# A change to a kernel

A Trainium2 kernel in Tile for eight cores. Each change is traced through the code before it is run; then its result is given, and at the end why.

## The inputs

From the reference program:

~~~python
kernel_name = 'mk_adj_preln_d1_adj_r2_a637f5'
_drawn_inputs = setup_float32
def setup_float32(seed: int=0):
    np.random.seed(seed)
    _w = jnp.asarray
    def _rec_inputs():
        import jax
        import jax.numpy as jnp
        _gk = jax.random.key(0)
        x = -0.0005207 + 1.001 * jax.random.normal(jax.random.fold_in(_gk, 1), (4096, 256), jnp.float32)
        _a = jax.random.bernoulli(jax.random.fold_in(_gk, 2), 0.00390625, (4096, 4096))
        _af = _a.astype(jnp.float32)
        adj = _af
        return (x, adj)
    x, adj = _rec_inputs()
    def _L0_gnn_setup():
        import jax, jax.numpy as jnp
        import numpy as np
        N = 2048
        INPUT_DIM = 256
        KEY_DIM = 64
        OUT_DIM = 256
        N_HEADS = 8
        IDENTITY_BIAS = 0.01
        MASK_VAL = 1e+16
        def _xavier(key, shape, gain=np.sqrt(2.0)):
            std = gain * np.sqrt(2.0 / (shape[-2] + shape[-1]))
            return jax.random.normal(key, shape, dtype=jnp.float32) * np.float32(std)
        key = jax.random.key(0)
        kx, ka, kk, kq, kv, ko = jax.random.split(key, 6)
        node_matrix = jax.random.normal(kx, (N, INPUT_DIM), dtype=jnp.float32)
        adjacency_matrix = jax.random.bernoulli(ka, 0.01, (N, N)).astype(jnp.float32)
        Wks = _xavier(kk, (N_HEADS, INPUT_DIM, KEY_DIM))
        Wqs = _xavier(kq, (N_HEADS, INPUT_DIM, KEY_DIM))
        Wvs = _xavier(kv, (N_HEADS, INPUT_DIM, KEY_DIM))
        Wo = _xavier(ko, (N_HEADS, KEY_DIM, OUT_DIM))
        return {'node_matrix': node_matrix, 'adjacency_matrix': adjacency_matrix, 'Wks': Wks, 'Wqs': Wqs, 'Wvs': Wvs, 'Wo': Wo}
    _L0_gnn_all = _L0_gnn_setup()
    _L0_gnn_in = {k: v for k, v in _L0_gnn_all.items() if k in ('Wks', 'Wqs', 'Wvs', 'Wo')}
    del _L0_gnn_all
    return {'x': x, 'adj': adj, 'L0_gnn_Wks': _L0_gnn_in['Wks'], 'L0_gnn_Wqs': _L0_gnn_in['Wqs'], 'L0_gnn_Wvs': _L0_gnn_in['Wvs'], 'L0_gnn_Wo': _L0_gnn_in['Wo']}
def setup_float32(seed=0):
    import zlib
    import numpy as np
    out = dict(_drawn_inputs(seed))
    spreads = {}
    factors = {}
    for name, (base, spread) in spreads.items():
        noise = np.random.default_rng([zlib.crc32(name.encode()), seed]).standard_normal(out[name].shape)
        drawn = base * np.exp(spread * noise) if base else spread * noise
        out[name] = jnp.asarray(drawn.astype(out[name].dtype))
    for name, factor in factors.items():
        out[name] = (out[name] * factor).astype(out[name].dtype)
    return out
def setup_inputs():
    return {k: jnp.asarray(v).astype(jnp.bfloat16) for k, v in setup_float32(0).items()}
~~~

## The kernel

This version passes the check below.

~~~python
from contextlib import ExitStack
import concourse.bass as bass
import concourse.tile as tile
from concourse import mybir
from concourse.masks import make_identity
BF = mybir.dt.bfloat16
F32 = mybir.dt.float32
ACTF = mybir.ActivationFunctionType
ALU = mybir.AluOpType
AX = mybir.AxisListType
H, D, KD, NQ, NK = 8, 256, 64, 512, 4096
NS = 8
VW = 129
EXP001 = 1.0100501670841680
PBUFS = 9
def input_shard_spec():
    rows = (("core_a", "core_b", "hbm"), None)
    return {"x": rows, "adj": rows}
def kernel(tc, ins, outs):
    with ExitStack() as ctx:
        body(tc, ins, outs, ctx)
def body(tc, ins, outs, ctx):
    nc = tc.nc
    x, adj = ins["x"], ins["adj"]
    wk, wq, wv, wo = (ins["L0_gnn_" + n] for n in ("Wks", "Wqs", "Wvs", "Wo"))
    out = outs[0]
    groups = [list(range(8))]
    const = ctx.enter_context(tc.tile_pool(name="const", bufs=1))
    work = ctx.enter_context(tc.tile_pool(name="work", bufs=2))
    stage = ctx.enter_context(tc.tile_pool(name="stage", bufs=6))
    ppool = ctx.enter_context(tc.tile_pool(name="p", bufs=PBUFS))
    spsum = ctx.enter_context(tc.tile_pool(name="s", bufs=2, space=bass.MemoryType.PSUM))
    opsum = ctx.enter_context(tc.tile_pool(name="o", bufs=2, space=bass.MemoryType.PSUM))
    ctx.enter_context(tc.manual_schedule())
    def after(a, b, reason):
        tc.add_manual_dep(a.ins, b.ins.name,
                          mybir.DependencyInfo(mybir.DependencyClass.Sync, mybir.DependencyReason.DATA),
                          reason=reason)
    x_sb = const.tile([128, 4, D], BF, name="x_sb")
    nc.sync.dma_start(out=x_sb[:], in_=x[:, :].rearrange("(t p) d -> p t d", p=128))
    wk_sb = const.tile([128, H, 2, KD], BF, name="wk_sb")
    wq_sb = const.tile([128, H, 2, KD], BF, name="wq_sb")
    wv_sb = const.tile([128, H, 2, KD], BF, name="wv_sb")
    for w_sb, w in ((wk_sb, wk), (wv_sb, wv), (wq_sb, wq)):
        nc.sync.dma_start(out=w_sb[:].rearrange("p h c k -> p h (c k)"),
                          in_=w[:, :, :].rearrange("h (p c) k -> p h (c k)", c=2))
    adjn, adj_dma = [], []
    def load_adj(b):
        a = stage.tile([128, 4, NQ], BF, name=f"adjn{b}", tag="stage")
        adj_dma.append(nc.sync.dma_start(
            out=a[:], in_=adj[:, b * NQ:(b + 1) * NQ].rearrange("(t p) c -> p t c", p=128)))
        adjn.append(a)
    load_adj(0)
    load_adj(1)
    epst = const.tile([128, 1], F32, name="epst")
    nc.vector.memset(epst[:], 1e-5)
    warm = const.tile([128, 1], F32, name="warm")
    nc.scalar.activation(out=warm[:], in_=epst[:], func=ACTF.Sqrt)
    ident = const.tile([128, 128], BF, name="ident")
    make_identity(nc, ident[:])
    eye = const.tile([128, 128], BF, name="eye")
    nc.gpsimd.tensor_scalar(out=eye[:], in0=ident[:], scalar1=EXP001, scalar2=0.0, op0=ALU.mult, op1=ALU.add)
    onehot = const.tile([128, 16], F32, name="onehot")
    nc.gpsimd.memset(onehot[:], 0.0)
    nc.gpsimd.memset(onehot[:, 7:8], 1.0)
    mine = const.tile([128, NS], F32, name="mine")
    pid = nc.vector.partition_id()
    nc.vector.tensor_copy(out=mine[:], in_=onehot[:, bass.ds(7 - pid, NS)])
    k_loc = [const.tile([128, 512], BF, name=f"kl{g}") for g in range(4)]
    v_loc = [const.tile([128, 4, VW], BF, name=f"vl{g}") for g in range(4)]
    k_all = [const.tile([128, NS, 512], BF, name=f"ka{g}") for g in range(4)]
    v_all = [const.tile([128, NS, 4 * VW], BF, name=f"va{g}") for g in range(4)]
    for g in range(4):
        nc.gpsimd.memset(v_loc[g][:, :, 64:65], 1.0)
    stats = const.tile([128, 4, 6], F32, name="stats")
    mv = const.tile([128, 4, 2], F32, name="mv")
    rstd = const.tile([128, 4], F32, name="rstd")
    nmr = const.tile([128, 4], F32, name="nmr")
    h_sb = const.tile([128, 4, D], BF, name="h_sb")
    for t in range(4):
        nc.vector.bn_stats(out=stats[:, t], in_=x_sb[:, t])
    for t in range(4):
        nc.vector.bn_aggr(out=mv[:, t], in_=stats[:, t])
    nc.scalar.activation(out=rstd[:], in_=mv[:, :, 1], func=ACTF.Sqrt, bias=epst[:])
    nc.vector.reciprocal(out=rstd[:], in_=rstd[:])
    nc.vector.scalar_tensor_tensor(out=nmr[:], in0=mv[:, :, 0], scalar=-1.0, in1=rstd[:], op0=ALU.mult, op1=ALU.mult)
    hT = const.tile([128, 2, NQ], BF, name="hT")
    tp = spsum.tile([128, 2, NQ], BF, name="tp", tag="s")
    for t in (0, 2, 1, 3):
        if t < 2:
            nc.vector.tensor_scalar(out=h_sb[:, t], in0=x_sb[:, t], scalar1=mv[:, t, 0:1], scalar2=rstd[:, t:t + 1],
                                    op0=ALU.subtract, op1=ALU.mult)
        else:
            nc.scalar.activation(out=h_sb[:, t], in_=x_sb[:, t], func=ACTF.Identity, scale=rstd[:, t:t + 1],
                                 bias=nmr[:, t:t + 1])
        hv = h_sb[:, t].rearrange("p (d c) -> p c d", c=2)
        for c in range(2):
            nc.tensor.transpose(tp[:, c, t * 128:(t + 1) * 128], hv[:, c], ident[:])
    nc.vector.tensor_scalar_max(out=hT[:, 0], in0=tp[:, 0], scalar1=0.0)
    nc.scalar.activation(out=hT[:, 1], in_=tp[:, 1], func=ACTF.Relu)
    nc.scalar.activation(out=warm[:], in_=epst[:], func=ACTF.Exp)
    qT = const.tile([128, H, NQ], BF, name="qT")
    def copy(eng, out, in_):
        return nc.scalar.copy(out=out, in_=in_) if eng is nc.scalar else eng.tensor_copy(out=out, in_=in_)
    def k_pair(g, eng):
        ps = opsum.tile([128, 2, 256], F32, name="kps", tag="o")
        for hh in range(2):
            for c in range(2):
                for par in range(2):
                    rhs = hT[:, c].rearrange("p (j r i) -> p r j i", j=2, r=2)[:, par]
                    nc.tensor.matmul(ps[par * 64:(par + 1) * 64, hh], lhsT=wk_sb[:, 2 * g + hh, c], rhs=rhs,
                                     start=(c == 0), stop=(c == 1))
        return copy(eng, k_loc[g][:], ps[:].rearrange("p h k -> p (h k)"))
    def v_pair(g, eng):
        ps = opsum.tile([128, 4, 2, 64], F32, name="vps", tag="o")
        for l in range(4):
            for c in range(2):
                nc.tensor.matmul(ps[:, l], lhsT=hT[:, c, l * 128:(l + 1) * 128],
                                 rhs=wv_sb[:, 2 * g:2 * g + 2, c], start=(c == 0), stop=(c == 1))
        o = v_loc[g][:]
        copy(eng, o[:, :, 0:64], ps[:, :, 0])
        return copy(eng, o[:, :, 65:129], ps[:, :, 1])
    def q_head(h, eng):
        ps = opsum.tile([128, NQ], F32, name="qps", tag="o")
        for c in range(2):
            for par in range(2):
                nc.tensor.matmul(ps[par * 64:(par + 1) * 64], lhsT=wq_sb[:, h, c], rhs=hT[:, c],
                                 start=(c == 0), stop=(c == 1))
        if eng is nc.scalar:
            nc.scalar.mul(out=qT[:, h], in_=ps[:], mul=KD ** -0.5)
        else:
            nc.vector.tensor_scalar_mul(out=qT[:, h], in0=ps[:], scalar1=KD ** -0.5)
    mT = const.tile([128, 32 * NQ + NQ], BF, name="mT")
    def mask(s):
        ps = spsum.tile([128, 4, NQ], BF, name="mps", tag="s")
        for l in range(4):
            for t in range(4):
                nc.tensor.transpose(ps[:, l, t * 128:(t + 1) * 128],
                                    adjn[s][:, t, l * 128:(l + 1) * 128], ident[:])
        nc.vector.tensor_copy(out=mT[:, s * 2048:(s + 1) * 2048], in_=ps[:].rearrange("p l q -> p (l q)"))
        dg = mT[:, s * 2048:s * 2048 + 2560].rearrange("p (l q) -> p l q", l=4)[:, :, 0:128]
        nc.vector.scalar_tensor_tensor(out=dg, in0=eye[:].unsqueeze(1).broadcast_to([128, 4, 128]),
                                       scalar=mine[:, s:s + 1], in1=dg, op0=ALU.mult, op1=ALU.max)
    def send(dst, src, sem):
        n = cc.remote_dma_broadcast_einops(dst[:], src, remote_sem=cc.sems[sem], repeat="R p f -> S p R f")
        cc.wait_inc(cc.sems[sem], n, acquire=[dst[:]])
        return cc.last_trigger
    def send_k(g):
        return send(k_all[g], k_loc[g][:], g)
    def send_v(g):
        return send(v_all[g], v_loc[g][:].rearrange("p l k -> p (l k)"), 4 + g)
    wo_sb = const.tile([128, 4, D], BF, name="wo_sb")
    cctx = tc.collective(replica_groups=groups, shared_outs=[t[:] for t in k_all + v_all], sems=8)
    cc = cctx.__enter__()
    k_pair(0, nc.vector)
    t0 = send_k(0)
    v_pair(0, nc.scalar)
    send_v(0)
    for b in range(2, 8):
        load_adj(b)
        after(adj_dma[b], t0, "queue behind the first exchange")
    nc.sync.dma_start(out=wo_sb[:], in_=wo[:, :, :].rearrange("(g h) k o -> (h k) g o", h=2))
    q_head(0, nc.vector)
    q_head(1, nc.scalar)
    mask(0)
    k_pair(1, nc.scalar)
    v_pair(1, nc.scalar)
    mask(1)
    k_pair(2, nc.scalar)
    v_pair(2, nc.scalar)
    k_pair(3, nc.scalar)
    v_pair(3, nc.scalar)
    for h in range(2, H):
        q_head(h, nc.scalar if h < 4 else nc.vector)
    units = [(h, 0, 4, [[kt] for kt in range(a, min(a + 3, 32))]) for h in range(H - 1) for a in range(0, 32, 3)]
    banks = [[8 * e + 2 * i + par for i in range(4)] for e in range(4) for par in range(2)]
    units += [(H - 1, t, t + 1, banks[a:a + 3]) for t in range(4) for a in range(0, 8, 3)]
    onat = [const.tile([128, 4, 128], BF, name=f"onat{g}") for g in range(4)]
    on = [const.tile([128, NQ], BF, name=f"on{g}") for g in range(4)]
    acc = const.tile([128, 4, D], F32, name="acc")
    fin = const.tile([128, 4, D], BF, name="fin")
    o_ps, s_of, p_of = {}, {}, {}
    def qk(n):
        h, t0, t1, bk = units[n]
        g, w = h // 2, (t1 - t0) * 128
        ps = spsum.tile([128, 1536], F32, name="sps", tag="s")
        for i in range(len(bk[0])):
            for k, kts in enumerate(bk):
                s, l = divmod(kts[i], 4)
                par, j = l % 2, l // 2
                r = slice(par * 64, par * 64 + 64)
                c0 = (h % 2) * 256 + j * 128
                nc.tensor.matmul(ps[:, k * 512 + i * w:k * 512 + (i + 1) * w], lhsT=k_all[g][r, s, c0:c0 + 128],
                                 rhs=qT[r, h, t0 * 128:t1 * 128], start=True, stop=True)
        s_of[n] = ps
    def ex(n):
        m = len(units[n][3]) * 512
        p = ppool.tile([128, 1536], BF, name="pt", tag="p")
        nc.scalar.activation(out=p[:, :m], in_=s_of.pop(n)[:, :m], func=ACTF.Exp)
        p_of[n] = p
    def mul(n, eng):
        h, t0, t1, bk = units[n]
        p = p_of[n]
        if t1 - t0 == 4:
            a, m = bk[0][0], len(bk) * 512
            eng.tensor_tensor(out=p[:, :m], in0=p[:, :m], in1=mT[:, a * NQ:a * NQ + m], op=ALU.mult)
            return
        mk = mT[:, :32 * NQ].rearrange("p (e i r q) -> p e r i q", e=4, i=4, r=2)
        for k, kts in enumerate(bk):
            pf = p[:, k * 512:k * 512 + 512].rearrange("p (i q) -> p i q", i=4)
            eng.tensor_tensor(out=pf, in0=pf, in1=mk[:, kts[0] // 8, kts[0] % 2, :, t0 * 128:t1 * 128], op=ALU.mult)
    def pv(n):
        h, t0, t1, bk = units[n]
        g, w = h // 2, (t1 - t0) * 128
        first, last = bk[0][0] == 0, bk[-1][-1] == 31
        if first:
            o_ps[h, t0] = opsum.tile([128, NQ], F32, name="ops", tag="o")
        o = o_ps[h, t0]
        p = p_of.pop(n)
        mms = [(k, i, kt, t) for k, kts in enumerate(bk) for i, kt in enumerate(kts) for t in range(t1 - t0)]
        for k, i, kt, t in mms:
            s, l = divmod(kt, 4)
            c0, q0 = l * VW + (h % 2) * 64, k * 512 + i * w + t * 128
            nc.tensor.matmul(o[:, t * 65:t * 65 + 65], lhsT=p[:, q0:q0 + 128], rhs=v_all[g][:, s, c0:c0 + 65],
                             start=first and (k, i, kt, t) == mms[0], stop=last and (k, i, kt, t) == mms[-1])
        if last:
            norm(h, t0, t1)
        return last
    def norm(h, t0, t1):
        n = t1 - t0
        o = o_ps[h, t0][:, :n * 65].rearrange("p (t k) -> p t k", k=65)
        sc, vc = (64, 0) if h % 2 == 0 else (0, 1)
        rc = work.tile([128, 4], F32, name="rc")
        nc.vector.reciprocal(out=rc[:, :n], in_=o[:, :, sc])
        nc.vector.tensor_tensor(out=onat[h // 2][:, t0:t1, (h % 2) * 64:(h % 2) * 64 + 64], in0=o[:, :, vc:vc + 64],
                                in1=rc[:, :n].unsqueeze(2).broadcast_to([128, n, 64]), op=ALU.mult)
    def flip(h, t0, t1):
        g, n = h // 2, t1 - t0
        ps = o_ps[h, t0][:].bitcast(BF)
        for t in range(t0, t1):
            nc.tensor.transpose(ps[:, (t - t0) * 128:(t - t0 + 1) * 128], onat[g][:, t], ident[:])
        nc.vector.tensor_copy(out=on[g][:, t0 * 128:t1 * 128], in_=ps[:, :n * 128])
    def proj(g0, g1, t0, t1, key, base, dst):
        n = t1 - t0
        ps = o_ps[key][:].rearrange("p (t d) -> p t d", d=D)[:, 2 - n:]
        for t in range(t0, t1):
            for g in range(g0, g1):
                nc.tensor.matmul(ps[:, t - t0], lhsT=on[g][:, t * 128:(t + 1) * 128], rhs=wo_sb[:, g],
                                 start=(g == g0), stop=(g == g1 - 1))
        nc.vector.tensor_add(out=dst[:, t0:t1], in0=ps, in1=base[:, t0:t1])
    extra = {}
    def at(i, f, *a):
        extra.setdefault(i, []).append((f, a))
    for s in range(2, 8):
        at((s - 2) * 1 + 1, mask, s)
    for g in range(1, 4):
        at(11 * (g - 1) + 2, send_k, g)
        at(11 * (g - 1) + 2, send_v, g)
    N = len(units)
    im = ip = 0
    for i in range(N + 12):
        if i < N:
            if i == 0:
                qk(0)
            if i + 1 < N:
                qk(i + 1)
            ex(i)
        for f, a in extra.get(i, []):
            f(*a)
        mlag, plag = (2, 6) if i < 11 else (0, 5) if i < 22 else (0, 3)
        while im <= min(i - mlag, N - 1):
            mul(im, nc.gpsimd if im % 7 == 3 and im < N - 6 else nc.vector)
            im += 1
        while ip <= min(i - plag, N - 1):
            h, q0, q1, _ = units[ip]
            if pv(ip):
                if h == 7:
                    at(i + 1, flip, h, q0, q1)
                    at(i + 1, proj, 3, 4, q0, q1, (h, q0), acc, fin)
                elif h % 2 == 1:
                    at(i + 2, flip, h, 0, 4)
                if h == 5:
                    at(i + 4, proj, 0, 3, 0, 2, (5, 0), x_sb, acc)
                    at(i + 6, proj, 0, 3, 2, 4, (5, 0), x_sb, acc)
            ip += 1
    cctx.__exit__(None, None, None)
    every = [stage.tile([128, NS, D], BF, name=f"every{i}", tag="stage") for i in range(4)]
    ov = out[:, :].rearrange("(r t p) d -> p r t d", r=8, p=128)
    with tc.collective(replica_groups=groups, shared_outs=[e[:] for e in every], sems=4) as cc:
        for t in range(4):
            cc.remote_dma_broadcast_einops(every[t][:], fin[:, t], remote_sem=cc.sems[t], repeat="R p f -> S p R f")
        for t in range(4):
            cc.wait_inc(cc.sems[t], 16, acquire=[every[t][:]])
    for t in range(4):
        nc.sync.dma_start(out=ov[:, :, t], in_=every[t][:])
~~~

## The check

Each version is built for the chip and then run in the instruction-level simulator with its race detector on. The run must end, and the outputs must be finite and agree with the reference within bounds. A version can fail by a data race, a semaphore race, a deadlock, NaN or inf, wrong values, a read of memory that it has not written, or a refusal by the build. The simulator fills memory that was never written with NaN and refuses most reads of bytes that still belong to an earlier tile. Tile gives a tile its slot at its first write; tiles of one tag take their slots in the order in which the code first writes them, while other ready work may be reordered; a deadlock over slots is found when the kernel is built. The race detector takes semaphore waits and drains, with what follows from them, as order. Queue order serves between TensorE's matmuls and transposes, except in the row-tile case below; on another engine it does not order a compute instruction's write after an earlier compute instruction's read, whatever the distance. It also counts as data races, when nothing orders them, two engines on one PSUM bank and 32-partition quadrant, reads included; two matmuls from different row tiles of one tiling mode into one bank and quadrant; and two Pool instructions in which different Q7 cores both read or both write the same 16 partitions, the cores being counted from each operand's start partition. A wait on an engine's compute instruction covers its earlier compute instructions. Most reads of SBUF or PSUM bytes last written under another tensor's name are refused, padding included.

## Change 1, to the kernel above

~~~diff
--- before.py
+++ after.py
@@ -12,7 +12,7 @@
 NS = 8
 VW = 129
 EXP001 = 1.0100501670841680
-PBUFS = 9
+PBUFS = 8
 def input_shard_spec():
     rows = (("core_a", "core_b", "hbm"), None)
     return {"x": rows, "adj": rows}
@@ -41,34 +41,37 @@
     wk_sb = const.tile([128, H, 2, KD], BF, name="wk_sb")
     wq_sb = const.tile([128, H, 2, KD], BF, name="wq_sb")
     wv_sb = const.tile([128, H, 2, KD], BF, name="wv_sb")
-    for w_sb, w in ((wk_sb, wk), (wv_sb, wv), (wq_sb, wq)):
-        nc.sync.dma_start(out=w_sb[:].rearrange("p h c k -> p h (c k)"),
-                          in_=w[:, :, :].rearrange("h (p c) k -> p h (c k)", c=2))
+    def load_w(h0, h1):
+        for w_sb, w in ((wk_sb, wk), (wv_sb, wv), (wq_sb, wq)):
+            nc.sync.dma_start(out=w_sb[:, h0:h1].rearrange("p h c k -> p h (c k)"),
+                              in_=w[h0:h1].rearrange("h (p c) k -> p h (c k)", c=2))
+    load_w(0, 2)
     adjn, adj_dma = [], []
     def load_adj(b):
-        a = stage.tile([128, 4, NQ], BF, name=f"adjn{b}", tag="stage")
+        a = stage.tile([128, 5, NQ], BF, name=f"adjn{b}", tag="stage")
         adj_dma.append(nc.sync.dma_start(
-            out=a[:], in_=adj[:, b * NQ:(b + 1) * NQ].rearrange("(t p) c -> p t c", p=128)))
+            out=a[:, 0:4], in_=adj[:, b * NQ:(b + 1) * NQ].rearrange("(t p) c -> p t c", p=128)))
         adjn.append(a)
-    load_adj(0)
-    load_adj(1)
+    for b in range(3):
+        load_adj(b)
     epst = const.tile([128, 1], F32, name="epst")
     nc.vector.memset(epst[:], 1e-5)
     warm = const.tile([128, 1], F32, name="warm")
     nc.scalar.activation(out=warm[:], in_=epst[:], func=ACTF.Sqrt)
     ident = const.tile([128, 128], BF, name="ident")
     make_identity(nc, ident[:])
-    eye = const.tile([128, 128], BF, name="eye")
-    nc.gpsimd.tensor_scalar(out=eye[:], in0=ident[:], scalar1=EXP001, scalar2=0.0, op0=ALU.mult, op1=ALU.add)
     onehot = const.tile([128, 16], F32, name="onehot")
     nc.gpsimd.memset(onehot[:], 0.0)
     nc.gpsimd.memset(onehot[:, 7:8], 1.0)
     mine = const.tile([128, NS], F32, name="mine")
-    pid = nc.vector.partition_id()
-    nc.vector.tensor_copy(out=mine[:], in_=onehot[:, bass.ds(7 - pid, NS)])
+    pid = nc.gpsimd.partition_id()
+    nc.gpsimd.tensor_copy(out=mine[:], in_=onehot[:, bass.ds(7 - pid, NS)])
+    mineg = const.tile([128, NS], F32, name="mineg")
+    nc.gpsimd.tensor_scalar(out=mineg[:], in0=mine[:], scalar1=-1.0, scalar2=0.0, op0=ALU.mult, op1=ALU.add)
     k_loc = [const.tile([128, 512], BF, name=f"kl{g}") for g in range(4)]
     v_loc = [const.tile([128, 4, VW], BF, name=f"vl{g}") for g in range(4)]
-    k_all = [const.tile([128, NS, 512], BF, name=f"ka{g}") for g in range(4)]
+    k_all = [const.tile([128, NS, 512], BF, name=f"ka{g}") for g in range(1, 4)]
+    k_head = [const.tile([128, NS, 256], BF, name=f"kh{h}") for h in range(2)]
     v_all = [const.tile([128, NS, 4 * VW], BF, name=f"va{g}") for g in range(4)]
     for g in range(4):
         nc.gpsimd.memset(v_loc[g][:, :, 64:65], 1.0)
@@ -86,8 +89,8 @@
     nc.vector.scalar_tensor_tensor(out=nmr[:], in0=mv[:, :, 0], scalar=-1.0, in1=rstd[:], op0=ALU.mult, op1=ALU.mult)
     hT = const.tile([128, 2, NQ], BF, name="hT")
     tp = spsum.tile([128, 2, NQ], BF, name="tp", tag="s")
-    for t in (0, 2, 1, 3):
-        if t < 2:
+    for t in (0, 3, 1, 2):
+        if t < 3:
             nc.vector.tensor_scalar(out=h_sb[:, t], in0=x_sb[:, t], scalar1=mv[:, t, 0:1], scalar2=rstd[:, t:t + 1],
                                     op0=ALU.subtract, op1=ALU.mult)
         else:
@@ -110,7 +113,11 @@
                     rhs = hT[:, c].rearrange("p (j r i) -> p r j i", j=2, r=2)[:, par]
                     nc.tensor.matmul(ps[par * 64:(par + 1) * 64, hh], lhsT=wk_sb[:, 2 * g + hh, c], rhs=rhs,
                                      start=(c == 0), stop=(c == 1))
-        return copy(eng, k_loc[g][:], ps[:].rearrange("p h k -> p (h k)"))
+        if g == 0:
+            copy(nc.vector, k_loc[0][:, 0:256], ps[:, 0])
+            copy(nc.scalar, k_loc[0][:, 256:512], ps[:, 1])
+        else:
+            copy(eng, k_loc[g][:], ps[:].rearrange("p h k -> p (h k)"))
     def v_pair(g, eng):
         ps = opsum.tile([128, 4, 2, 64], F32, name="vps", tag="o")
         for l in range(4):
@@ -131,47 +138,57 @@
         else:
             nc.vector.tensor_scalar_mul(out=qT[:, h], in0=ps[:], scalar1=KD ** -0.5)
     mT = const.tile([128, 32 * NQ + NQ], BF, name="mT")
-    def mask(s):
-        ps = spsum.tile([128, 4, NQ], BF, name="mps", tag="s")
-        for l in range(4):
+    def diag(s):
+        dm = work.tile([128, 128], BF, name="dm")
+        nd = work.tile([128, 128], BF, name="nd")
+        nc.gpsimd.tensor_scalar(out=dm[:], in0=ident[:], scalar1=mine[:, s:s + 1], scalar2=EXP001,
+                                op0=ALU.mult, op1=ALU.mult)
+        nc.gpsimd.tensor_scalar(out=nd[:], in0=ident[:], scalar1=mineg[:, s:s + 1], scalar2=1.0,
+                                op0=ALU.mult, op1=ALU.add)
+        v = dgv(adjn[s])
+        for c, op in ((nd, ALU.mult), (dm, ALU.add)):
+            nc.gpsimd.tensor_tensor(out=v, in0=v, in1=c[:].unsqueeze(1).broadcast_to([128, 4, 128]), op=op)
+    def dgv(a):
+        return a[:, 0:5].rearrange("p t c -> p (t c)")[:, 0:2560].rearrange("p (t c) -> p t c", t=4)[:, :, 0:128]
+    nmask = [0]
+    def mask(s, half):
+        nmask[0] += 1
+        ps = opsum.tile([128, 2, NQ], BF, name="mps", tag="o")
+        for l in range(2):
             for t in range(4):
-                nc.tensor.transpose(ps[:, l, t * 128:(t + 1) * 128],
-                                    adjn[s][:, t, l * 128:(l + 1) * 128], ident[:])
-        nc.vector.tensor_copy(out=mT[:, s * 2048:(s + 1) * 2048], in_=ps[:].rearrange("p l q -> p (l q)"))
-        dg = mT[:, s * 2048:s * 2048 + 2560].rearrange("p (l q) -> p l q", l=4)[:, :, 0:128]
-        nc.vector.scalar_tensor_tensor(out=dg, in0=eye[:].unsqueeze(1).broadcast_to([128, 4, 128]),
-                                       scalar=mine[:, s:s + 1], in1=dg, op0=ALU.mult, op1=ALU.max)
+                k0 = (2 * half + l) * 128
+                nc.tensor.transpose(ps[:, l, t * 128:(t + 1) * 128], adjn[s][:, t, k0:k0 + 128], ident[:])
+        o = s * 2048 + half * 1024
+        nc.vector.tensor_copy(out=mT[:, o:o + 1024], in_=ps[:].rearrange("p l q -> p (l q)"))
     def send(dst, src, sem):
         n = cc.remote_dma_broadcast_einops(dst[:], src, remote_sem=cc.sems[sem], repeat="R p f -> S p R f")
         cc.wait_inc(cc.sems[sem], n, acquire=[dst[:]])
         return cc.last_trigger
     def send_k(g):
-        return send(k_all[g], k_loc[g][:], g)
+        return send(k_all[g - 1], k_loc[g][:], g)
     def send_v(g):
         return send(v_all[g], v_loc[g][:].rearrange("p l k -> p (l k)"), 4 + g)
+    def send_kh(h):
+        return send(k_head[h], k_loc[0][:, h * 256:(h + 1) * 256], 8 * h)
     wo_sb = const.tile([128, 4, D], BF, name="wo_sb")
-    cctx = tc.collective(replica_groups=groups, shared_outs=[t[:] for t in k_all + v_all], sems=8)
+    cctx = tc.collective(replica_groups=groups, shared_outs=[t[:] for t in k_head + k_all + v_all], sems=9)
     cc = cctx.__enter__()
-    k_pair(0, nc.vector)
-    t0 = send_k(0)
+    diag(0)
+    diag(1)
+    k_pair(0, None)
+    t0 = send_kh(0)
     v_pair(0, nc.scalar)
+    diag(2)
     send_v(0)
-    for b in range(2, 8):
+    for b in range(3, 8):
         load_adj(b)
         after(adj_dma[b], t0, "queue behind the first exchange")
+    load_w(2, 8)
     nc.sync.dma_start(out=wo_sb[:], in_=wo[:, :, :].rearrange("(g h) k o -> (h k) g o", h=2))
     q_head(0, nc.vector)
-    q_head(1, nc.scalar)
-    mask(0)
-    k_pair(1, nc.scalar)
-    v_pair(1, nc.scalar)
-    mask(1)
-    k_pair(2, nc.scalar)
-    v_pair(2, nc.scalar)
-    k_pair(3, nc.scalar)
-    v_pair(3, nc.scalar)
-    for h in range(2, H):
-        q_head(h, nc.scalar if h < 4 else nc.vector)
+    for s in range(2):
+        mask(s, 0)
+        mask(s, 1)
     units = [(h, 0, 4, [[kt] for kt in range(a, min(a + 3, 32))]) for h in range(H - 1) for a in range(0, 32, 3)]
     banks = [[8 * e + 2 * i + par for i in range(4)] for e in range(4) for par in range(2)]
     units += [(H - 1, t, t + 1, banks[a:a + 3]) for t in range(4) for a in range(0, 8, 3)]
@@ -180,6 +197,11 @@
     acc = const.tile([128, 4, D], F32, name="acc")
     fin = const.tile([128, 4, D], BF, name="fin")
     o_ps, s_of, p_of = {}, {}, {}
+    def kt_of(h, r, s, j):
+        if h < 2:
+            return k_head[h][r, s, j * 128:j * 128 + 128]
+        c0 = (h % 2) * 256 + j * 128
+        return k_all[h // 2 - 1][r, s, c0:c0 + 128]
     def qk(n):
         h, t0, t1, bk = units[n]
         g, w = h // 2, (t1 - t0) * 128
@@ -189,8 +211,7 @@
                 s, l = divmod(kts[i], 4)
                 par, j = l % 2, l // 2
                 r = slice(par * 64, par * 64 + 64)
-                c0 = (h % 2) * 256 + j * 128
-                nc.tensor.matmul(ps[:, k * 512 + i * w:k * 512 + (i + 1) * w], lhsT=k_all[g][r, s, c0:c0 + 128],
+                nc.tensor.matmul(ps[:, k * 512 + i * w:k * 512 + (i + 1) * w], lhsT=kt_of(h, r, s, j),
                                  rhs=qT[r, h, t0 * 128:t1 * 128], start=True, stop=True)
         s_of[n] = ps
     def ex(n):
@@ -248,31 +269,51 @@
                 nc.tensor.matmul(ps[:, t - t0], lhsT=on[g][:, t * 128:(t + 1) * 128], rhs=wo_sb[:, g],
                                  start=(g == g0), stop=(g == g1 - 1))
         nc.vector.tensor_add(out=dst[:, t0:t1], in0=ps, in1=base[:, t0:t1])
-    extra = {}
+    todo = [(i + 1, True, mask, 2 + i // 2, i % 2) for i in range(12)]
+    todo += [(i - 2, False, diag, i) for i in range(3, 8)] + [(5, False, send_kh, 1)]
+    for i, g in ((9, 1), (24, 2), (44, 3)):
+        todo += [(i, True, k_pair, g, nc.vector), (i + 1, True, v_pair, g, nc.vector),
+                 (i + 1, False, send_k, g), (i + 1, False, send_v, g)]
+    todo += [(i, True, q_head, h, nc.vector) for i, h in ((6, 1), (18, 2), (28, 3), (39, 4), (50, 5), (61, 6), (72, 7))]
+    todo.sort(key=lambda e: e[0])
+    live = set()
+    done = {}
     def at(i, f, *a):
-        extra.setdefault(i, []).append((f, a))
-    for s in range(2, 8):
-        at((s - 2) * 1 + 1, mask, s)
-    for g in range(1, 4):
-        at(11 * (g - 1) + 2, send_k, g)
-        at(11 * (g - 1) + 2, send_v, g)
+        done.setdefault(i, []).append((f, a))
     N = len(units)
     im = ip = 0
     for i in range(N + 12):
+        if i == 0:
+            qk(0)
+        if i + 1 < N:
+            qk(i + 1)
         if i < N:
-            if i == 0:
-                qk(0)
-            if i + 1 < N:
-                qk(i + 1)
             ex(i)
-        for f, a in extra.get(i, []):
+        for f, a in done.get(i, []):
             f(*a)
-        mlag, plag = (2, 6) if i < 11 else (0, 5) if i < 22 else (0, 3)
-        while im <= min(i - mlag, N - 1):
-            mul(im, nc.gpsimd if im % 7 == 3 and im < N - 6 else nc.vector)
+        bank = 0
+        while todo and todo[0][0] <= i:
+            if todo[0][1]:
+                if bank or len(live) > 1:
+                    break
+                bank = 1
+            e = todo.pop(0)
+            e[2](*e[3:])
+        if i < 14:
+            mlag, plag = 3, 7
+        elif i < 30:
+            mlag, plag = 1, 5
+        elif i < N - 12:
+            mlag, plag = 0, 3
+        else:
+            mlag, plag = 0, 1
+        while im <= min(i - mlag, N - 1) and units[im][3][-1][-1] < 2 * nmask[0]:
+            mul(im, nc.gpsimd if im % (3 if im < 22 else 7) == 2 and im < N - 6 else nc.vector)
             im += 1
-        while ip <= min(i - plag, N - 1):
+        while ip <= min(i - plag, im - 1):
             h, q0, q1, _ = units[ip]
+            if h not in live:
+                live.add(h)
             if pv(ip):
                 if h == 7:
                     at(i + 1, flip, h, q0, q1)
@@ -282,7 +323,11 @@
                 if h == 5:
                     at(i + 4, proj, 0, 3, 0, 2, (5, 0), x_sb, acc)
                     at(i + 6, proj, 0, 3, 2, 4, (5, 0), x_sb, acc)
+                at(i + (0 if h % 2 == 0 else 6 if h == 5 else 2), live.discard, h)
+                if h % 2 == 0:
+                    live.discard(h)
             ip += 1
+    assert not todo
     cctx.__exit__(None, None, None)
     every = [stage.tile([128, NS, D], BF, name=f"every{i}", tag="stage") for i in range(4)]
     ov = out[:, :].rearrange("(r t p) d -> p r t d", r=8, p=128)
~~~

### Trace

1. Hunks in order.
 - `PBUFS` goes from 9 to 8, one 3072-byte slot less.
 - Weights load through `load_w(0, 2)`, then `load_w(2, 8)` later on the sync queue.
 - `adjn` tiles become `[128, 5, NQ]`, tag "stage". Three load up front, five later.
 - `eye` goes, `mineg` is new, and `mine` moves to gpsimd.
 - `k_all` has three tiles (g = 1..3), and `k_head` has two.
 - The normalisation split becomes t < 3 on vector.
 - `k_pair(0)` copies on two engines.
 - `diag` edits `adjn` on gpsimd. `mask` does halves in tag "o".
 - `send_kh` uses semaphores 0 and 8, with `sems=9`.
 - `qk` reads through `kt_of`.
 - `extra` becomes `todo`, `done` and `live`. Lags change, and `mul` is gated by `nmask`.

2. Space. Stage grows 6 x 1024 = 6144; `dm` and `nd` add 4 x 256 = 1024; p shrinks 3072; `eye` frees 256; `mineg` adds about 32. Net is about +3.9 KB. Total: const about 145,400 (`mT` 33,792, `v_all` 33,024, K tiles 32,768, `qT` 8,192, the rest), work 1,088, stage 30,720, p 24,576, so about 201,800. The Trainium skill's SBUF page gives about 208 KiB usable, or 212,992. About 11 KB remain. PSUM: "s" is 2 x 3 banks and "o" 2 x 1. A half mask is 2 x 512 x 2 = 2048 bytes, one bank.

3. Does `dgv` hit the diagonal? The flat row has 2560 elements, split in four of 640. Block t starts at 640t = 512t + 128t, which is row block t, column 128t. The largest index is 3·640 + 127 = 2047, inside the DMA-written `a[:, 0:4]`. The fifth row only makes the view divisible and is never accessed.

4. Mask values. `nd` is `ident * -mine + 1`: 0 on the diagonal for the own shard, else 1. `dm` is `ident * mine * EXP001`. Then v·nd + dm gives the bf16 of 1.01 on the diagonal and the old value elsewhere. The old code gave max(1.01, 0 or 1), the same. `mine` comes from `onehot`, written earlier by gpsimd. All operands are SBUF with start partition 0, so each Q7 core keeps its own 16 partitions. `dm` is rewritten two diags later, and Tile orders the slot by its release.

5. K layout. `k_loc[0][:, 0:256]` is head 0, and `kt_of` reads `j * 128` in `k_head[h]`. For h >= 2, `k_all[h // 2 - 1]` matches `send_k`'s `k_all[g - 1]`. In `k_pair(0)`, vector and ACT read the same PSUM bank. The Trainium skill's PSUM page makes such reads collide, but they are two accesses of one tile, which Tile serialises. Semaphores are 0, 8, 1..3 and 4..7: each of nine serves one exchange.

6. Can the sync queue lock? `adjn6` needs `adjn0` released by `mask(0, 0)` and `mask(0, 1)`; `adjn7` needs `mask(1, *)`. `load_w(2, 8)` and `wo_sb` queue behind them. Before those masks come `diag(0)`, `diag(1)`, `k_pair(0)`, `v_pair(0)` and `q_head(0)`, which touch only heads 0 and 1, loaded by `load_w(0, 2)`. `diag(2)` needs `adjn2`, one of the three early loads. No path returns to the late loads.

7. Is everything emitted before `qk` reads it? Head h starts at unit 11h, and `qk(11h)` is emitted at the top of trip 11h-1, so the limit is trip 11h-2. One bank item is allowed per trip. Trips:
 - 1 to 5: `mask(2,0)` to `mask(4,0)`, `diag(3)` to `diag(7)`; trip 5 also `send_kh(1)`.
 - 6: `mask(4,1)`; `q_head(1)` breaks on `bank`. 7: `q_head(1)` (limit 9).
 - 8 `mask(5,0)`, 9 `mask(5,1)`, 10 `mask(6,0)`, 11 `k_pair(1)`, 12 `mask(6,1)`, 13 `v_pair(1)` with both sends, 14 and 15 `mask(7,*)`.
 - 18 `q_head(2)` (limit 20).
 Each diag precedes its mask: diag 3 in trip 1 against trip 3, diag 5 in trip 3 against trip 8.

8. `nmask` is 4 before the loop, 10 after trip 6, and 13, 13, 14, 14, 15, 16 after trips 10 to 15. In trip 11 unit 8 needs 26 < 26, so it stalls. It passes in trip 12 (26 < 28). Unit 9 (29) passes in trip 14 (< 30), unit 10 (31) in trip 15 (< 32). So no `mul` is emitted before its mask.

9. Do eight p slots lock under the stall? For `ex(i)` it is enough that `pv(i-8)` is emitted by trip i-1. Trip 7 emits pv 0, one each up to pv 6 in trip 13. Trip 14 has plag 5 and `im` = 10, so it emits pv 7, 8 and 9. Trip 15 emits pv 10. `ex(8)` needs pv 0 (trip 7), `ex(14)` pv 6 (trip 13), `ex(15)` pv 7 (trip 14). It is met; afterwards the lag is 5 or less. Each `pv` needs a `mul` already emitted, through `im - 1`.

10. "o" slots, middle. Head 1 ends with pv 21 in trip 26; head 2 opens in trip 27, so `live` holds two. `flip` and the discard come in trip 28 before `todo`, so `q_head(3)` goes out there (limit 31). `k_pair(2)` and `v_pair(2)` went out in 24 and 25 with `live` = {1}. Head 3 ends in trip 46; `q_head(4)` in 39 (limit 42), `k_pair(3)` 44, `v_pair(3)` 45, `q_head(5)` 50 (limit 53), `q_head(6)` 61 (limit 64).

11. Head 5 ends with pv 65 in trip 68. `flip` is in 70, `proj` in 72 and 74, the discard in 74 after that `proj`. Head 6 opens in 69, so `q_head(7)`, due at 72, waits until 74. Its limit is 75. It takes the slot whose last accessor was just emitted. It passes by one trip.

12. The end. N = 77 + 12 = 89. Trip 77 sets plag 1 and emits pv 74, 75 and 76, all head 6, whose slot `norm` releases. Then one pv per trip: the quarter ending in trip 80 flips in 81, where the next quarter takes the other slot, and the third opens in 84, after that `proj`. pv 88 comes in trip 89, its `flip` in 90, inside 101 trips. `todo` is empty, so `assert not todo` holds.

13. Engine neighbours. Gpsimd gets `mul` at `im % 3 == 2` up to unit 21; operands are SBUF. `diag(7)` stands before `send_kh(1)` and waits only for `adjn7`, released by masks emitted before the loop. The sends have the same order on each core, so a blocking wait has its partner's send ahead of it. Which engine runs `wait_inc` is not shown.

14. `w[h0:h1]`, `nc.gpsimd.partition_id()` and a pointer scalar on gpsimd `tensor_scalar` are new forms. The Trainium skill does not say anything against them; a small chance of a refusal remains.

15. Weighing. No read precedes its writer, no slot cycle was found, and the values agree. The riskiest new access is `qk(77)` on `qT[:, 7]`, closed by `at(i + (0 if h % 2 == 0 else 6 if h == 5 else 2), live.discard, h)`, which frees `q_head(7)` in trip 74. The forecast is a pass.

Verdict before the run: it passes the check (chance of passing: 83 in 100).

### Result

The version passed the check.

## Why change 1 passed

A near version deadlocked:

~~~text
concourse.bass_interp.DeadlockException: Deadlock detected!
Tile qps_1014 (needed by I-1015, InstMatmult from kernel.py::134) is waiting for a slot of tag 'o' of pool 'o' (bufs=2); all of that tag's slots are held by ops_756, ops_995.
If the tiles on a line above must be live at the same time, raise bufs= for their tag or give some of them another tag.
Core 0, ins I-1016, InstMatmult from kernel.py::134 deadlocked waiting for instruction I-1015, InstMatmult from kernel.py::134 to start in instruction I-1016
Core 0, ins I-1017, InstMatmult from kernel.py::134 deadlocked waiting for instruction I-1016, InstMatmult from kernel.py::134 to start in instruction I-1017
[cut]
~~~

From that version to this one (the hunks that bear on the fault; one other is left out):

~~~diff
--- before.py
+++ after.py
@@ -268,30 +270,34 @@
                                  start=(g == g0), stop=(g == g1 - 1))
         nc.vector.tensor_add(out=dst[:, t0:t1], in0=ps, in1=base[:, t0:t1])
-    extra = {}
+    todo = [(i + 1, True, mask, 2 + i // 2, i % 2) for i in range(12)]
+    todo += [(i - 2, False, diag, i) for i in range(3, 8)] + [(5, False, send_kh, 1)]
+    for i, g in ((9, 1), (24, 2), (44, 3)):
+        todo += [(i, True, k_pair, g, nc.vector), (i + 1, True, v_pair, g, nc.vector),
+                 (i + 1, False, send_k, g), (i + 1, False, send_v, g)]
+    todo += [(i, True, q_head, h, nc.vector) for i, h in ((6, 1), (18, 2), (28, 3), (39, 4), (50, 5), (61, 6), (72, 7))]
+    todo.sort(key=lambda e: e[0])
+    live = set()
+    done = {}
     def at(i, f, *a):
-        extra.setdefault(i, []).append((f, a))
-    for i in range(12):
-        at(i + 1, mask, 2 + i // 2, i % 2)
-    for i in range(3, 8):
-        at(i - 2, diag, i)
-    at(5, send_kh, 1)
-    for i, g in ((9, 1), (24, 2), (44, 3)):
-        at(i, k_pair, g, nc.vector)
-        at(i + 1, v_pair, g, nc.vector)
-        at(i + 2, send_k, g)
-        at(i + 2, send_v, g)
-    for i, h in ((6, 1), (18, 2), (28, 3), (39, 4), (50, 5), (61, 6), (72, 7)):
-        at(i, q_head, h, nc.vector)
+        done.setdefault(i, []).append((f, a))
     N = len(units)
     im = ip = 0
     for i in range(N + 12):
+        if i == 0:
+            qk(0)
+        if i + 1 < N:
+            qk(i + 1)
         if i < N:
-            if i == 0:
-                qk(0)
-            if i + 1 < N:
-                qk(i + 1)
             ex(i)
-        for f, a in extra.get(i, []):
+        for f, a in done.get(i, []):
             f(*a)
+        bank = 0
+        while todo and todo[0][0] <= i:
+            if todo[0][1]:
+                if bank or len(live) > 1:
+                    break
+                bank = 1
+            e = todo.pop(0)
+            e[2](*e[3:])
         if i < 14:
             mlag, plag = 3, 7
@@ -302,9 +308,11 @@
         else:
             mlag, plag = 0, 1
-        while im <= min(i - mlag, N - 1):
-            mul(im, nc.gpsimd if im % 7 == 3 and im < N - 6 else nc.vector)
+        while im <= min(i - mlag, N - 1) and units[im][3][-1][-1] < 2 * nmask[0]:
+            mul(im, nc.gpsimd if im % (3 if im < 22 else 7) == 2 and im < N - 6 else nc.vector)
             im += 1
-        while ip <= min(i - plag, N - 1):
+        while ip <= min(i - plag, im - 1):
             h, q0, q1, _ = units[ip]
+            if h not in live:
+                live.add(h)
             if pv(ip):
                 if h == 7:
@@ -316,5 +324,9 @@
                     at(i + 4, proj, 0, 3, 0, 2, (5, 0), x_sb, acc)
                     at(i + 6, proj, 0, 3, 2, 4, (5, 0), x_sb, acc)
+                at(i + (0 if h % 2 == 0 else 6 if h == 5 else 2), live.discard, h)
+                if h % 2 == 0:
+                    live.discard(h)
             ip += 1
+    assert not todo
     cctx.__exit__(None, None, None)
     every = [stage.tile([128, NS, D], BF, name=f"every{i}", tag="stage") for i in range(4)]
~~~

The PSUM tag "o" has two slots and serves every head's `ops` plus the `kps`, `vps`, `qps` and `mps` tiles. An odd head keeps its slot past `norm`, because `flip` reuses `o_ps[h, t0]` two trips later (one trip later for head 7), and head 5 keeps it through two `proj` calls. Since `tc.manual_schedule()` keeps each engine's written order here, if a `qps` tile is first written while two `ops` are held and the use that frees one is emitted later, the build cannot go on. The slots come from the check text and the message, the fixed order from the kernel's `tc.manual_schedule()`.

The near version registered `q_head(3)` under trip 28 before the loop. Head 1 ends with pv 21 in trip 26 and appended its `flip` to the same list for trip 28, so the flip came after the matmul. Head 2 had opened in trip 27. The message names tiles, not heads, but its numbers fit: tiles and instructions share one count (`qps_1014`, I-1015), and the 18 numbers between `ops_995` and `qps_1014` are the 12 matmuls of pv 22, then in trip 28 `sps`, its three matmuls, `pt` and its activation. So `ops_995` is head 2, `ops_756` head 1 and `qps_1014` that `q_head`.

This version runs `for f, a in done.get(i, []):` before `todo`, and `if bank or len(live) > 1:` holds bank work back while two accumulators are live. `live.add(h)` marks an opening; an odd head's discard is queued after its `flip` or last `proj`, and an even head is discarded at once, after its `norm`. In trip 28 the flip and discard come first; in trip 72 `q_head(7)` waits until 74, before `qk(77)` in trip 76.

On a chip. No chip run of this version is shown, and a pass in the simulator leaves that open.

The trace in hindsight. The forecast was right. Step 10 decided it: with heads 1 and 2 both live, the flip and discard come in trip 28 before `todo`, the very order the near version lacked. Step 11 followed the same guard through trips 72 to 74. Step 13 rested on an unseen point, the engine of `wait_inc`; by default it executes nothing and holds no engine. The pass settles step 14's doubt about a refusal of the new forms in this build.

To carry over. When helper tiles share a two-slot PSUM tag with long-lived accumulators in a software pipeline, list for each trip which accumulators are live and whether the last use that frees one is emitted before the helper's first write.
